# A change to a kernel

A Trainium2 kernel in raw Bass. Each change is traced through the code before it is run; then its result is given, and at the end why.

## The inputs

From the reference program:

~~~python
kernel_name = 'mk_xattn_ffn_d4_seqx_r4_135bb7'
~~~

The reference program's inputs, by name, type and shape:

~~~text
x: float32 [16, 112, 256]
ctx_1024: float32 [16, 375, 256]
mask_BxSxS2_bk1: bool [16, 112, 375]
mask_Bx1xS2_ik0: int32 [16, 1, 375]
L0_xattn_Wk: float32 [256, 256]
L0_xattn_bk: float32 [256]
L0_xattn_Wq: float32 [256, 256]
L0_xattn_bq: float32 [256]
L0_xattn_Wc: float32 [256, 256]
L0_xattn_bc: float32 [256]
L0_ffn_Wr: float32 [256, 8]
L0_ffn_W1: float32 [8, 256, 1024]
L0_ffn_b1: float32 [8, 1024]
L0_ffn_W2: float32 [8, 1024, 256]
L0_ffn_b2: float32 [8, 256]
L1_xattn_Wq: float32 [256, 16, 64]
L1_xattn_Wk: float32 [256, 16, 64]
L1_xattn_Wv: float32 [256, 16, 64]
L1_xattn_Wo: float32 [16, 64, 256]
L1_xattn_proj: float32 [128, 64]
L1_ffn_w1: float32 [8, 256, 128]
L1_ffn_b1: float32 [8, 128]
L1_ffn_w2: float32 [8, 128, 256]
L1_ffn_b2: float32 [8, 256]
L1_ffn_centroids: float32 [8, 256]
L1_ffn_w_route: float32 [8, 256]
L2_xattn_Wq: float32 [256, 1024]
L2_xattn_Wk: float32 [256, 1024]
L2_xattn_Wv: float32 [256, 1024]
L2_xattn_Wo: float32 [1024, 256]
L2_xattn_bo: float32 [256]
L2_ffn_rw1: float32 [256, 256]
L2_ffn_rb1: float32 [256]
L2_ffn_rw2: float32 [256, 8]
L2_ffn_rb2: float32 [8]
L2_ffn_ew1: float32 [8, 256, 512]
L2_ffn_eb1: float32 [8, 512]
L2_ffn_ew2: float32 [8, 512, 256]
L2_ffn_eb2: float32 [8, 256]
L3_xattn_Wq: float32 [256, 256]
L3_xattn_bq: float32 [256]
L3_xattn_Wk: float32 [256, 256]
L3_xattn_bk: float32 [256]
L3_xattn_Wv: float32 [256, 256]
L3_xattn_bv: float32 [256]
L3_xattn_Wo: float32 [256, 256]
L3_xattn_bo: float32 [256]
L3_ffn_Wg: float32 [256, 8]
L3_ffn_bg: float32 [8]
L3_ffn_W1: float32 [8, 256, 256]
L3_ffn_b1: float32 [8, 256]
L3_ffn_W2: float32 [8, 256, 256]
L3_ffn_b2: float32 [8, 256]
~~~

## The kernel

This version passes the check below. Parts that the changes do not touch are left out, as marked.

~~~python
from contextlib import ExitStack
import numpy as np
import concourse.bass as bass
from concourse import mybir
F32 = mybir.dt.float32
F16 = mybir.dt.float16
BF16 = mybir.dt.bfloat16
U32 = mybir.dt.uint32
ALU = mybir.AluOpType
ACT = mybir.ActivationFunctionType
AX = mybir.AxisListType
B, S, D = 16, 112, 256
SK, KT, KP = 375, 3, 125
DC = D // 128
H = 16
E = 8
GT = 4
G = B // GT
GW = GT * S
LN_EPS = 1e-5
HI, LO = 0, 1
PARTS = ((LO, HI), (HI, LO), (HI, HI))
WS = 64.0
# ... lines 24 to 34 left out
    def sb(self, name, shape, dt=F32):
        return self.stack.enter_context(self.nc.sbuf_tensor(f"{self.tag}_{name}", shape, dt))
# ... lines 37 to 40 left out
    def sem(self, name):
        self.sems.append(self.nc.alloc_semaphore(f"{self.tag}_{name}"))
        return self.sems[-1]
def wait_for(eng, sem, value):
    if not isinstance(value, int) or value > 0:
# ... lines 46 to 60 stand in the diff
                pool.wait_ge(blank, 1)
                pool.affine_select(out=ident[:, :], in_=ident[:, :], compare_op=ALU.not_equal, fill=1.0,
                                   base=0, pattern=[[-1, 128]], channel_multiplier=1).then_inc(made, 1)
                pool.iota(iota8[:, :], pattern=[[1, E]], base=0, channel_multiplier=0,
                          allow_small_or_imprecise_dtypes=True).then_inc(made, 1)
def layernorm_phase(nc, tag, X, XT, ident, xn=None, fetch=None, prepare=None, prepare_act=None, kept=None):
    ACT_ROWS = 10
    with ExitStack() as st:
# ... lines 69 to 75 left out
        xn = m.sb("xn", [S, B, D]) if xn is None else xn
# ... lines 77 to 79 left out
        act_rows, dve_rows, turned, evacuated = (m.sem(n) for n in ("act_rows", "dve_rows", "turned", "evac"))
        with nc.Block() as block:
            if fetch is not None:
                @block.sync
                def _(sp):
                    fetch(sp)
            if prepare is not None:
                @block.gpsimd
                def _(pool):
                    prepare(pool)
# ... lines 90 to 93 left out
            def _(dve):
                def statistics(g):
                    for b in range(g * GT, (g + 1) * GT):
                        dve.bn_stats(stats[:, b, :], X[:, b, :]).then_inc(stats_done, 1)
                def aggregate(g):
                    dve.wait_ge(stats_done, (g + 1) * GT)
                    for b in range(g * GT, (g + 1) * GT):
                        dve.bn_aggr(mean_var[:, b, :], stats[:, b, :]).then_inc(mv_done, 1)
                def invert(g):
                    dve.wait_ge(std_done, g + 1)
                    dve.reciprocal(rstd[:, g * GT:(g + 1) * GT], std[:, g * GT:(g + 1) * GT]).then_inc(rstd_done, 1)
                def shifts(g):
                    dve.wait_ge(rstd_done, g + 1)
                    dve.scalar_tensor_tensor(shift[:, g * GT:(g + 1) * GT], mean_var[:, g * GT:(g + 1) * GT, 0], -1.0,
                                             rstd[:, g * GT:(g + 1) * GT], ALU.mult, ALU.mult).then_inc(shift_done, 1)
# ... lines 109 to 134 left out
                def root(g):
                    act.wait_ge(mv_done, (g + 1) * GT)
                    act.activation(std[:, g * GT:(g + 1) * GT], mean_var[:, g * GT:(g + 1) * GT, 1], ACT.Sqrt,
                                   bias=eps[:, 0:1]).then_inc(std_done, 1)
# ... lines 139 to 170 left out
        self.X, self.XT, self.ident, self.xn, self.banks = X, XT, ident, rows, banks
# ... lines 172 to 177 left out
        self.rstd_done, self.shift_done, self.act_rows, self.dve_rows = (
            m.sem(n) for n in ("ln_rstd", "ln_shift", "ln_act_rows", "ln_dve_rows"))
        self.turned, self.act_taken, self.dve_taken = (m.sem(n) for n in ("ln_turned", "ln_act_taken", "ln_dve_taken"))
    def begin(self, dve):
        dve.memset(self.eps[:, :], LN_EPS).then_inc(self.eps_made, 1)
    def statistics(self, dve, g):
        for b in range(g * GT, (g + 1) * GT):
            dve.bn_stats(self.stats[:, b, :], self.X[:, b, :]).then_inc(self.stats_done, 1)
    def aggregate(self, dve, g):
        dve.wait_ge(self.stats_done, (g + 1) * GT)
        for b in range(g * GT, (g + 1) * GT):
            dve.bn_aggr(self.mean_var[:, b, :], self.stats[:, b, :]).then_inc(self.mv_done, 1)
    def invert(self, dve, g):
        dve.wait_ge(self.std_done, g + 1)
        dve.reciprocal(self.rstd[:, g * GT:(g + 1) * GT], self.std[:, g * GT:(g + 1) * GT]).then_inc(self.rstd_done, 1)
    def shifts(self, dve, g):
        dve.wait_ge(self.rstd_done, g + 1)
        dve.scalar_tensor_tensor(self.shift[:, g * GT:(g + 1) * GT], self.mean_var[:, g * GT:(g + 1) * GT, 0], -1.0,
                                 self.rstd[:, g * GT:(g + 1) * GT], ALU.mult, ALU.mult).then_inc(self.shift_done, 1)
    def normalise_dve(self, dve, g):
        dve.wait_ge(self.rstd_done, g + 1)
        for b in range(g * GT, (g + 1) * GT):
            dve.tensor_scalar(self.xn[:, b, :], self.X[:, b, :], self.mean_var[:, b, 0:1], self.rstd[:, b:b + 1],
                              ALU.subtract, ALU.mult).then_inc(self.dve_rows, 1)
    def take_dve(self, dve, g, c, place):
        dve.wait_ge(self.turned, place + 1)
        dve.tensor_copy(self.XT[:, c, g * GW:(g + 1) * GW], self.banks[g][c][:, 0:GW]).then_inc(self.dve_taken, 1)
    def begin_act(self, act):
        act.wait_ge(self.eps_made, 1)
        act.activation(self.warm[:, :], self.eps[:, :], ACT.Sqrt)
    def root(self, act, g):
        act.wait_ge(self.mv_done, (g + 1) * GT)
        act.activation(self.std[:, g * GT:(g + 1) * GT], self.mean_var[:, g * GT:(g + 1) * GT, 1], ACT.Sqrt,
                       bias=self.eps[:, 0:1]).then_inc(self.std_done, 1)
    def normalise_act(self, act, g):
        act.wait_ge(self.shift_done, g + 1)
        for b in range(g * GT, (g + 1) * GT):
            act.activation(self.xn[:, b, :], self.X[:, b, :], ACT.Identity, bias=self.shift[:, b:b + 1],
                           scale=self.rstd[:, b:b + 1]).then_inc(self.act_rows, 1)
    def take_act(self, act, g, c, place):
        act.wait_ge(self.turned, place + 1)
        act.copy(self.XT[:, c, g * GW:(g + 1) * GW], self.banks[g][c][:, 0:GW]).then_inc(self.act_taken, 1)
    def turn(self, pe, g, rows_done, count):
        pe.wait_ge(rows_done, count)
        for c in range(DC):
            for t in range(GT):
                mm = pe.transpose(self.banks[g][c][:, t * S:(t + 1) * S], self.xn[:, g * GT + t, c * 128:(c + 1) * 128],
                                  self.ident[0:S, 0:S])
            mm.then_inc(self.turned, 1)
# ... lines 227 to 230 left out
        self.ctxT, self.given = ctxT, {"k": Wk, "q": Wq, "v": Wv}
        self.v = m.sb("v", [128, 2, KT, inner])
        self.w16 = {w: m.sb(f"w{w}16", [128, 2, DC, inner], F16) for w in ("q", "k", "v")}
# ... lines 234 to 238 left out
        self.w_hi, self.w_split, self.kc_hi, self.kc_split = (m.sem(n) for n in ("w_hi", "w_split", "kc_hi", "kc_split"))
    def load_context(self, sp, b):
        sp.dma_start(self.kc[:, b % 2, :, :], self.ctxT[b].rearrange("(c p) s -> p c s", p=128)).then_inc(self.kc_in[b % 2], 16)
    def fetch(self, sp):
        for w in ("k", "q", "v"):
            sp.dma_start(self.staged[w], chunked(self.given[w])).then_inc(self.w_in[w], 16)
        for b in range(2):
            self.load_context(sp, b)
# ... lines 247 to 257 left out
    def high_context(self, act, b):
        act.wait_ge(self.kc_in[b], 16)
        act.copy(self.kc16[:, b, HI, :, :], self.kc[:, b, :, :]).then_inc(self.kc_hi, 1)
# ... lines 261 to 264 left out
def wide_attention_phase(nc, tag, X, XT, ident, given, Wo, bo, mask):
    HD, NP = 64, H // 2
    C = NP
    INNER = H * HD
    TURN, WEIGH = 2, 3
    NPAIR = B * NP
    FIRST, LAST = -9, NPAIR + WEIGH + 1
# ... lines 272 to 277 left out
        found = []
# ... lines 279 to 293 left out
        found = units_at(s)
# ... lines 295 to 297 left out
    number = {unit: n for n, unit in enumerate(order)}
    keys = {unit: n for n, unit in enumerate(u for u in order if u[0] == "k")}
    values = {unit: n for n, unit in enumerate(u for u in order if u[0] == "v")}
    queries = {unit: n for n, unit in enumerate(u for u in order if u[0] == "q")}
    with ExitStack() as st:
        m = Mem(nc, st, tag)
        v, kc, kc16, kc_in, kc_hi, kc_split = given.v, given.kc, given.kc16, given.kc_in, given.kc_hi, given.kc_split
        wq16, wk16, wv16 = (given.w16[w] for w in ("q", "k", "v"))
        wo16 = m.sb("wo16", [128, 2, C, D], F16)
        bo_bc = m.sb("bo_bc", [S, D])
        k16 = m.sb("k16", [128, 2, C, SK], F16)
        q16 = m.sb("q16", [128, 2, 2, C, GW], F16)
        mask_raw = m.sb("mask_raw", [S, 2, SK], mask.dtype)
# ... lines 311 to 313 left out
        wo = q16[:, 1, :, :, :].rearrange("p z c s -> p (z c s)").bitcast(F32)[:, 0:C * D].rearrange("p (c d) -> p c d", d=D)
        rest_in = m.sem("rest_in")
        mask_in = [m.sem(f"mask_in{i}") for i in range(2)]
        x_hi, x_split = m.sem("x_hi"), m.sem("x_split")
        projected = m.sem("projected")
        emptied = [m.sem(f"emptied{i}") for i in range(2)]
        k_hi, k_done, q_hi, q_done = (m.sem(n) for n in ("k_hi", "k_done", "q_hi", "q_done"))
        mask_made, scored, least_done, exp_done = (m.sem(n) for n in ("mask_made", "scored", "least", "exp_done"))
# ... lines 322 to 339 left out
        norm = Normalised(m, X, XT, ident, space[:, 0:B * D].rearrange("s (b d) -> s b d", d=D),
                          [[s_bank[:, c, :] for c in range(DC)], [t_bank[:, c, :] for c in range(DC)], y_bank,
                           [t_bank[:, c, :] for c in range(DC)]])
        def count(unit):
            return number[unit] // 2 + 1
        with nc.Block() as block:
# ... lines 346 to 367 left out
                def split_context(b):
                    pool.wait_ge(kc_hi, b + 1)
                    pool.tensor_tensor(kc16[:, b % 2, LO, :, :], kc[:, b % 2, :, :], kc16[:, b % 2, HI, :, :],
                                       ALU.subtract).then_inc(kc_split, 1)
# ... lines 372 to 392 left out
                def high_context(b):
                    act.wait_ge(kc_in[b % 2], 16 * (b // 2 + 1))
                    if b >= 2:
                        act.wait_ge(projected, number["v", b - 2, (2, 1)] + 1)
                    act.copy(kc16[:, b % 2, HI, :, :], kc[:, b % 2, :, :]).then_inc(kc_hi, 1)
# ... lines 398 to 505 left out
                def invert(p):
                    dve.wait_ge(exp_done, 2 * p + 2)
                    dve.reciprocal(inv[:, p % 4, :], total[:, p % 4, :]).then_inc(inverted, 1)
# ... lines 509 to 589 left out
            def _(pe):
# ... lines 591 to 642 left out
                def turn(p):
# ... lines 644 to 671 left out
                for s in steps:
# ... lines 673 to 678 left out
                    if s == -2:
                        pe.wait_ge(norm.act_taken, 4)
# ... lines 681 to 683 left out
                    if 0 <= s - TURN < NPAIR:
                        turn(s - TURN)
                    for unit in units_at(s):
# ... lines 687 to 693 stand in the diff
    VW = 2 * HD
    CONST_M, CONST_MASK = 32768.0, 65504.0
    KS = 48 + (2 if mask is not None else 0)
    KM = KS + 2
    SLOTS = ((HI, HI), (LO, HI), (HI, LO))
# ... lines 699 to 712 stand in the diff
            found += [("turn_n", b, 0)] if t == TURN_N else []
            found += [("out", b, 0)] if t == OUT else []
        return [u for u in found if u[0] == "v"] + [u for u in found if u[0] != "v"]
    order = [unit for s in range(FIRST, LAST + 1) for unit in units_at(s)]
    number = {unit: n for n, unit in enumerate(order)}
# ... lines 718 to 722 left out
    earlier = {use: shared[n - 3] for n, use in enumerate(shared) if n >= 3}
    with ExitStack() as st:
        m = Mem(nc, st, tag)
        wq = m.sb("wq", [128, DC, D])
        wk = m.sb("wk", [128, DC, D])
        wo = m.sb("wo", [128, DC, D])
        bqT = m.sb("bqT", [128, 2])
        bkT = m.sb("bkT", [128, 2])
        bo_bc = m.sb("bo_bc", [S, D])
        kc = m.sb("kc", [128, 3, DC, SK])
        kc16 = m.sb("kc16", [128, 4, 2, DC, SK], F16)
        wk16 = m.sb("wk16", [128, 2, DC, D], F16)
        const = m.sb("const", [2, GW], F16)
        k = m.sb("k", [128, 4, NP, SK], F16)
        q = m.sb("q", [128, 2, NP, GW], F16)
        values = m.sb("values", [KP, 2, KT, H, VW])
        ident16 = m.sb("ident16", [S, S], F16)
        if Wv is not None:
            wv = m.sb("wv", [128, DC, D])
            wv16 = m.sb("wv16", [128, 2, DC, D], F16)
            bvT = m.sb("bvT", [128, DC])
        else:
            v_in_sb = m.sb("v_in_sb", [KP, 2, KT, D])
        if mask is not None:
# ... lines 747 to 753 stand in the diff
        k_in = [m.sem(f"k_in{i}") for i in range(4)]
# ... lines 755 to 757 left out
        mask_in, mask_made = m.sem("mask_in"), m.sem("mask_made")
        projected, emptied = m.sem("projected"), m.sem("emptied")
        high_made, low_made, v_made = m.sem("high_made"), m.sem("low_made"), m.sem("v_made")
# ... lines 761 to 804 stand in the diff
        mx = m.sb("mx", [S, 2, H])
        m16 = m.sb("m16", [S, 2, 2, 2, NP], F16)
# ... lines 807 to 811 left out
        yT = m.sb("yT", [128, DC, S])
# ... lines 813 to 818 stand in the diff
                def stack_keys(b):
                    u = b % 4
                    sp.wait_ge(low_made, raw_number["k", b, 1] + 1)
                    if b >= 4:
                        sp.wait_ge(shifted, NP * (b - 3))
                    for r in range(2):
# ... lines 825 to 827 left out
                        if mask is not None:
                            if b == 0 and r == 0:
                                sp.wait_ge(mask_made, 1)
                            sp.dma_start(k[64 * r + 48:64 * r + 50, u, :, :],
                                         mask_row[b:2 * B:B, :].unsqueeze(1).to_broadcast([2, NP, SK])).then_inc(k_in[u], 16)
                def stack_queries(g, r):
                    sp.wait_ge(low_made, raw_number["q", g, r] + 1)
                    if g >= 2:
                        sp.wait_ge(shifted, NP * GT * (g - 1))
                    for i, (part, _) in enumerate(SLOTS):
                        sp.dma_start(q[64 * r + 16 * i:64 * r + 16 * i + 16, g % 2, :, :],
                                     q_parts[:, part, r, :]).then_inc(q_in[g % 2], 16)
                def stack_maxima(b):
                    g, t = divmod(b, GT)
                    sp.wait_ge(emptied, number["m", b, 0] + 1)
# ... lines 843 to 854 stand in the diff
                            load_values(sp, b)
# ... lines 856 to 861 left out
            def _(pool):
                def split(unit):
# ... lines 864 to 873 left out
                    pool.wait_ge(emptied, number[unit] + 1)
# ... lines 875 to 877 left out
                def split_context(b):
# ... lines 879 to 894 stand in the diff
                            if b >= 2:
                                pool.wait_ge(weighed, 4 * (b - 1))
# ... lines 897 to 904 stand in the diff
                def exponentiate(p):
# ... lines 906 to 908 left out
                    act.activation(PT[:, p % 4, :, :], pair_bank[slot["turned", p]][0:KP, :, 0:KT * S],
                                   ACT.Exp).then_inc(exp_done, 1)
                def high_context(b):
                    act.wait_ge(kc_in[b % 3], 16 * (b // 3 + 1))
                    if b >= 4:
                        act.wait_ge(projected, number[("v", b - 4, 2) if Wv is not None else ("k", b - 4, 1)] + 1)
                    act.copy(kc16[:, b % 4, HI, :, :], kc[:, b % 3, :, :]).then_inc(kc_hi, 1)
                def take_y(b):
                    act.wait_ge(weighed, 4 * b + 4)
                    if b >= 1:
                        act.wait_ge(projected, number["turn_y", b - 1, 0] + 1)
                    act.copy(y_sb[:, :, :], y_bank[:, 0:4 * S].rearrange("p (n s) -> p n s", s=S)).then_inc(y_out, 1)
                def evacuate(unit):
                    kind, b, c = unit
                    act.wait_ge(projected, number[unit] + 1)
                    if kind in "kq":
                        n = raw_number[unit]
# ... lines 926 to 931 stand in the diff
                        if b >= 2:
                            act.wait_ge(weighed, 4 * (b - 1))
                        act.mul(values[:, b % 2, c, :, 0:HD], p_bank[0:KP, 0:D].rearrange("p (h d) -> p h d", d=HD),
                                1.0 / WS).then_inc(emptied, 1)
                    elif kind == "m":
                        if b >= 2:
                            act.wait_ge(m_in[b % 2], 32 * (b // 2))
# ... lines 939 to 953 stand in the diff
                    if 0 <= p < NPAIR:
# ... lines 955 to 961 left out
            def _(dve):
# ... lines 963 to 967 left out
                def split_maxima(b):
                    most = mx[:, b % 2, :].rearrange("s (n r) -> s r n", r=2)
                    dve.wait_ge(max_done, NP * (b + 1))
                    dve.tensor_scalar(m16[:, b % 2, :, 0, :], most, -1.0 / CONST_M, None, ALU.mult).then_inc(split_hi, 1)
# ... lines 972 to 974 left out
                def normalise(b):
                    n = number["turn_y", b, 0]
                    heads = p_bank[0:S, :].rearrange("s (h d) -> s h d", d=VW)
                    dve.wait_ge(projected, n + 1)
                    dve.reciprocal(inv[:, :], heads[:, :, HD]).then_inc(inverted, 1)
                    dve.wait_ge(inverted, b + 1)
                    dve.tensor_tensor(yn[:, b % 2, :].rearrange("s (h d) -> s h d", d=HD), heads[:, :, 0:HD],
                                      inv[:, :].unsqueeze(2).to_broadcast([S, H, HD]), ALU.mult).then_inc(emptied, 1)
                def add_out(b):
# ... lines 984 to 998 stand in the diff
                        if s == 8 * b + 7:
# ... lines 1000 to 1006 stand in the diff
                        if kind == "out":
                            add_out(b)
                dve.wait_ge(emptied, len(order))
            @block.tensor
            def _(pe):
                def claim(use):
# ... lines 1013 to 1015 left out
                    return pair_bank[slot[use]]
                def score(p):
                    bank = claim(("score", p))
                    b, pair = divmod(p, NP)
# ... lines 1020 to 1025 stand in the diff
                            pe.wait_ge(q_in[g % 2], 16 * 2 * len(SLOTS) * (g // 2 + 1))
                    for r in range(2):
                        mm = pe.matmul(bank[0:S, r, 0:SK], q[64 * r:64 * r + KS, g % 2, pair, t * S:(t + 1) * S],
                                       k[64 * r:64 * r + KS, b % 4, pair, :], start=True, stop=True)
# ... lines 1030 to 1042 left out
                def weigh(n):
# ... lines 1044 to 1047 left out
                    if blk == 0:
                        if ctx is not None:
                            pe.wait_ge(v_made, b + 1)
                        else:
                            pe.wait_ge(emptied, number["v", b, 2] + 1)
# ... lines 1053 to 1061 left out
                def project(unit):
                    kind, b, c = unit
                    n = number[unit]
# ... lines 1065 to 1070 stand in the diff
                    elif kind == "k":
                        pe.wait_ge(w_split, 1)
                        pe.wait_ge(kc_split, b + 1)
                        for n, (x, z) in enumerate(PARTS):
                            for i in range(DC):
# ... lines 1076 to 1081 stand in the diff
                    elif kind == "v":
                        pe.wait_ge(w_split, 2)
                        for n, (x, z) in enumerate(PARTS):
                            for i in range(DC):
                                mm = pe.matmul(p_bank[0:KP, 0:D], kc16[:, b % 4, x, i, c * KP:(c + 1) * KP], wv16[:, z, i, :],
                                               start=n == i == 0, stop=(n, i) == (2, DC - 1))
                    elif kind == "m":
                        pe.wait_ge(split_done, b + 1)
                        if b == 0:
                            pe.wait_ge(ident_made, 1)
                        mm = pe.matmul(p_bank[0:32, 0:S], m16[:, b % 2, :, :, :].rearrange("s r i n -> s (r i n)"), ident16[:, :],
                                       start=True, stop=True)
                    elif kind == "turn_y":
                        pe.wait_ge(y_out, b + 1)
                        for blk in range(4):
                            mm = pe.transpose(p_bank[0:S, blk * 128:(blk + 1) * 128], y_sb[:, blk, :], ident[:, :])
                    elif kind == "turn_n":
# ... lines 1099 to 1109 stand in the diff
                    if 0 <= p < NPAIR:
                        score_turned(p)
# ... lines 1112 to 1115 left out
def linear_attention_phase(nc, tag, X, XT, ident, ctxT, Wq, Wk, projT, Wv, Wo):
    DH, M, EPS = 64, 128, 1e-3
    RATIO = 1.0 / float(np.sqrt(M))
    C = H // 2
    INNER = H * DH
# ... lines 1121 to 1125 left out
    LAST = SLOTS * (B - 1) + 36
    FEATURES_AT = {5: (0, 0), 7: (0, 1), 9: (0, 2), 10: (1, 0), 12: (1, 1), 14: (1, 2)}
    VALUES_AT = {8: (0, 0), 9: (1, 0), 11: (2, 0), 12: (0, 1), 13: (1, 1), 15: (2, 1)}
    def units_at(s):
        found = []
# ... lines 1131 to 1148 left out
    place, position, holder, before = {}, 0, {}, {}
# ... lines 1150 to 1158 left out
    with ExitStack() as st:
        m = Mem(nc, st, tag)
        wq16 = m.sb("wq16", [128, 2, DC, INNER], F16)
        wk16 = m.sb("wk16", [128, 2, DC, INNER], F16)
        wv16 = m.sb("wv16", [128, 2, DC, INNER], F16)
        wo = m.sb("wo", [128, C, D])
# ... lines 1165 to 1171 left out
        wk_in, w_in, rest_in = m.sem("wk_in"), m.sem("w_in"), m.sem("rest_in")
        wk_hi, wk_split, w_hi, w_split = (m.sem(n) for n in ("wk_hi", "wk_split", "w_hi", "w_split"))
# ... lines 1174 to 1176 left out
        projected = {kind: m.sem(f"{kind}_made") for kind in ("k", "features", "v", "q", "qf")}
        k_hi, k_done, q_hi, q_done, v_hi, v_done = (m.sem(n) for n in ("k_hi", "k_done", "q_hi", "q_done", "v_hi", "v_done"))
        f_evac, f_hi, f_low, qp_done, ones_made = (m.sem(n) for n in ("f_evac", "f_hi", "f_low", "qp_done", "ones"))
# ... lines 1180 to 1195 left out
        def load_context(sp, b):
            sp.dma_start(kc[:, b % 2, :, :], ctxT[b].rearrange("(c p) s -> p c s", p=128)).then_inc(kc_in[b % 2], 16)
# ... lines 1198 to 1228 left out
            def _(sp):
                for b in range(2, B):
                    sp.wait_ge(kc_split, b - 1)
                    load_context(sp, b)
            @block.gpsimd
            def _(pool):
                def split_context(b):
                    pool.wait_ge(kc_hi, b + 1)
                    pool.tensor_tensor(kc16[:, b % 2, LO, :, :], kc[:, b % 2, :, :], kc16[:, b % 2, HI, :, :],
                                       ALU.subtract).then_inc(kc_split, 1)
# ... lines 1239 to 1269 left out
                def high_context(b):
                    act.wait_ge(kc_in[b % 2], 16 * (b // 2 + 1))
                    if b >= 2:
                        act.wait_ge(projected["v"], vals["v", b - 2, (2, 1)] + 1)
                    act.copy(kc16[:, b % 2, HI, :, :], kc[:, b % 2, :, :]).then_inc(kc_hi, 1)
# ... lines 1275 to 1572 left out
def dense_ffn_phase(nc, tag, X, XT, gates, ident, W1, W2, b1, b2, Wr, cent, following):
    F = 128
# ... lines 1575 to 1593 left out
        def fetch(sp):
            sp.dma_start(cn[:, :], cent).then_inc(small_in, 16)
            sp.dma_start(wr[:, :, E:LW], chunked(Wr)).then_inc(small_in, 16)
            sp.dma_start(b2s[:, :], b2).then_inc(small_in, 16)
            sp.dma_start(w1[:, :, :, :], W1.rearrange("e (c p) f -> p e c f", p=128)).then_inc(w_in, 16)
            sp.dma_start(w2[:, :, :], W2.rearrange("e p f -> p e f")).then_inc(w_in, 16)
            sp.dma_start(b1s[:, :, :], b1).then_inc(w_in, 16)
# ... lines 1601 to 1604 left out
        both = m.sb("both", [S, B, LW])
# ... lines 1606 to 1633 left out
            def _(sp):
                following.fetch(sp)
# ... lines 1636 to 1829 left out
        self.kind = kind
# ... lines 1831 to 1836 left out
        self.before = m.sb("before", [S, S], F16)
        self.ones = m.sb("ones", [S, S], F16)
        self.edges = m.sb("edges", [S, B * S // 128])
        self.index = m.sb("index", [S, self.tiles])
# ... lines 1841 to 1844 left out
        self.blank, self.made = m.sem("blank"), m.sem("made")
# ... lines 1846 to 1924 left out
    def fetch(self, sp):
        sp.dma_start(self.bias[:, :], self.b12).then_inc(self.bias_in, 16)
        for n in range(self.RING):
            self.load(sp, n)
# ... lines 1929 to 1953 left out
def route_phase(nc, tag, X, XT, ident, iota8, r, w, xnd, biasd, Wr, xn, x2, bias=None, rw1=None, rb1=None):
    kind = r.kind
# ... lines 1956 to 1961 left out
        weights_in, logits_done, link, hid, hid_evac, xn_stored = (
            m.sem(n) for n in ("weights_in", "logits_done", "link", "hid", "hid_evac", "xn_stored"))
# ... lines 1964 to 2003 left out
            def _(pool):
                for i, g in enumerate((1, 3)):
                    low_parts(pool, g).then_inc(x2_low[1], 1)
                r.constants(pool)
# ... lines 2008 to 2080 left out
def experts_phase(nc, tag, X, XT, ident, r, w, xnd, ytd, func, xn=None, out=None):
    K, NT, F, FC = r.K, r.tiles, w.F, w.FC
# ... lines 2083 to 2115 left out
        ident16, ones16, warm = m.sb("ident16", [128, 128], F16), m.sb("ones16", [128, 128], F16), m.sb("warm", [128, 1])
# ... lines 2117 to 2488 left out
def build(nc, a, out, stop=8):
    with ExitStack() as st:
        m = Mem(nc, st, "all")
        X = m.sb("X", [S, B, D])
        XT = m.sb("XT", [128, DC, B * S])
        gates = m.sb("gates", [S, E, B])
        ident = m.sb("ident", [128, 128])
        iota8 = m.sb("iota8", [128, E])
# ... lines 2497 to 2503 stand in the diff
                w = Weights(nc, Mem(nc, st2, f"w{t}"), W1, W2, b12, F)
                with ExitStack() as st3:
                    xn = w.rows_space() if F == 1024 else Mem(nc, st2 if add_xn else st3, f"x{t}").sb("xn", [S, B, D])
                    x2 = w.parts_space() if F == 1024 else Mem(nc, st3, f"y{t}").sb("x2", [S, B, 2, D], F16)
                    route_phase(nc, f"q{t}", X, XT, ident, iota8, r, w, xnd, biasd, Wr, xn, x2, bias=bias, rw1=rw1, rb1=rb1)
# ... lines 2509 to 2515 stand in the diff
        def sub2():
            linear_attention_phase(nc, "a2", X, XT, ident, a["ctxT"], a["L1_Wq"], a["L1_Wk"], a["L1_projT"],
# ... lines 2518 to 2526 left out
        def sub6():
            narrow_attention_phase(nc, "a6", X, XT, ident, a["ctxT"], a["L3_Wq"], a["L3_Wk"], a["L3_xattn_Wo"],
                                   a["L3_xattn_bo"], a["L3_bq"], a["L3_bk"], Wv=a["L3_xattn_Wv"], bv=a["L3_bv"],
                                   mask=a["mask_Bx1xS2_ik0"])
# ... lines 2531 to 2578 left out
~~~

## The check

Each version is built for the chip and then run in the instruction-level simulator with its race detector on. The run must end, and the outputs must be finite and agree with the reference within bounds. A version can fail by a data race, a semaphore race, a deadlock, NaN or inf, wrong values, a read of memory that it has not written, or a refusal by the build. The simulator fills memory that was never written with NaN and refuses most reads of bytes that still belong to an earlier tile.

## Change 1, to the kernel above

~~~diff
--- before.py
+++ after.py
@@ -46,15 +46,11 @@
         eng.wait_ge(sem, value)
 def chunked(w):
     return w.rearrange("(c p) m -> p c m", p=128)
-def load_phase(nc, x, X, ident, iota8):
+def load_phase(nc, ident, iota8):
     with ExitStack() as st:
         m = Mem(nc, st, "load")
-        x_in, blank, made = m.sem("x_in"), m.sem("blank"), m.sem("made")
+        blank, made = m.sem("blank"), m.sem("made")
         with nc.Block() as block:
-            @block.sync
-            def _(sp):
-                sp.dma_start(X[:, :, :], x.rearrange("b s d -> s b d")).then_inc(x_in, 16)
-                sp.wait_ge(x_in, 16)
             @block.gpsimd
             def _(pool):
                 pool.memset(ident[:, :], 0.0).then_inc(blank, 1)
@@ -687,7 +683,7 @@
                         project(unit)
                     if 0 <= s - WEIGH < NPAIR:
                         weigh(s - WEIGH)
-def narrow_attention_phase(nc, tag, X, XT, ident, ctxT, Wq, Wk, Wo, bo, bq, bk, ctx=None, Wv=None, bv=None, mask=None):
+def narrow_attention_phase(nc, tag, X, XT, ident, ctxT, Wq, Wk, Wo, bo, bq, bk, ctx=None, Wv=None, bv=None, mask=None, x=None):
     HD, NP = 16, H // 2
     LAG = 13
     NPAIR = B * NP
@@ -699,14 +695,16 @@
     N_STACK = 2 * len(SLOTS) + (2 if mask is not None else 0)
     N_CONST = 2 * (2 if mask is not None else 1)
     FIRST, LAST = -29, 8 * (B - 1) + LAG + 13
+    RAMP = [("k", 0, 0), ("k", 0, 1), ("k", 1, 0), ("k", 1, 1), ("q", 0, 0), ("q", 0, 1)]
     K_AT, Q_AT, V_AT, M_AT = (-16, -12), (-29, -21), (5, 6, 11), 9
     TURN_Y, TURN_N, OUT = LAG + 9, LAG + 10, LAG + 13
     def units_at(s):
-        found = [("w", 0, 0)] if s == FIRST and bv is not None else []
+        found = [("w", 0, 0)] if s == FIRST + 8 and bv is not None else []
+        found += [RAMP[s - FIRST]] if s - FIRST < len(RAMP) else []
         for b in range(B):
             t = s - 8 * b
-            found += [("k", b, K_AT.index(t))] if t in K_AT else []
-            found += [("q", b // GT, Q_AT.index(t))] if t in Q_AT and b % GT == 0 else []
+            found += [("k", b, K_AT.index(t))] if t in K_AT and b >= 2 else []
+            found += [("q", b // GT, Q_AT.index(t))] if t in Q_AT and b % GT == 0 and b > 0 else []
             found += [("v", b, V_AT.index(t))] if t in V_AT and Wv is not None else []
             found += [("m", b, 0)] if t == M_AT else []
             found += [("turn_y", b, 0)] if t == TURN_Y else []
@@ -747,7 +745,9 @@
             mask_raw = m.sb("mask_raw", [2 * B, SK], mask.dtype)
             mask_row = m.sb("mask_row", [2 * B, SK], F16)
             mask_const = m.sb("mask_const", [2, GW], F16)
-        weights_in, ident_made, bias_scaled = (m.sem(n) for n in ("weights_in", "ident_made", "bias_scaled"))
+        wk_in, wq_in, rest_in, ident_made, bias_scaled = (
+            m.sem(n) for n in ("wk_in", "wq_in", "rest_in", "ident_made", "bias_scaled"))
+        x_in = [m.sem(f"x_in{g}") for g in range(G)]
         const_made, const_in, ones_made = (m.sem(n) for n in ("const_made", "const_in", "ones_made"))
         w_hi, w_split, kc_hi, kc_split = (m.sem(n) for n in ("w_hi", "w_split", "kc_hi", "kc_split"))
         kc_in = [m.sem(f"kc_in{i}") for i in range(3)]
@@ -761,44 +761,11 @@
         scored, max_done, split_hi, split_done = (m.sem(n) for n in ("scored", "max_done", "split_hi", "split_done"))
         shifted, exp_done, weighed, y_out = (m.sem(n) for n in ("shifted", "exp_done", "weighed", "y_out"))
         inverted, biased = m.sem("inverted"), m.sem("biased")
-        n_weights = 6 + (2 if Wv is not None else 0)
+        N_REST = 2 + (2 if Wv is not None else 0)
         def load_context(sp, b):
             sp.dma_start(kc[:, b % 3, :, :], ctxT[b].rearrange("(c p) s -> p c s", p=128)).then_inc(kc_in[b % 3], 16)
         def load_values(sp, b):
             sp.dma_start(v_in_sb[:, b % 2, :, :], ctx[b].rearrange("(j p) d -> p j d", p=KP)).then_inc(v_in[b % 2], 16)
-        def fetch(sp):
-            sp.dma_start(wk[:, :, :], chunked(Wk)).then_inc(weights_in, 16)
-            sp.dma_start(bkT[:, :], bk).then_inc(weights_in, 16)
-            sp.dma_start(wq[:, :, :], chunked(Wq)).then_inc(weights_in, 16)
-            sp.dma_start(bqT[:, :], bq).then_inc(weights_in, 16)
-            sp.dma_start(wo[:, :, :], chunked(Wo)).then_inc(weights_in, 16)
-            sp.dma_start(bo_bc[:, :], bo.unsqueeze(0).to_broadcast([S, D])).then_inc(weights_in, 16)
-            if Wv is not None:
-                sp.dma_start(wv[:, :, :], chunked(Wv)).then_inc(weights_in, 16)
-                sp.dma_start(bvT[:, :], bv).then_inc(weights_in, 16)
-            if mask is not None:
-                for i in range(2):
-                    sp.dma_start(mask_raw[i * B:(i + 1) * B, :], mask.rearrange("b o s -> b (o s)")).then_inc(mask_in, 16)
-            for b in range(3):
-                load_context(sp, b)
-            if ctx is not None:
-                for b in range(2):
-                    load_values(sp, b)
-            for r in range(2):
-                sp.wait_ge(const_made, 1)
-                sp.dma_start(k[64 * r + KS:64 * r + KM, :, :, :].rearrange("p u n s -> p (u n) s"),
-                             const[:, 0:SK].unsqueeze(1).to_broadcast([2, 4 * NP, SK])).then_inc(const_in, 16)
-            if mask is not None:
-                for r in range(2):
-                    sp.wait_ge(const_made, 2)
-                    sp.dma_start(q[64 * r + 48:64 * r + 50, :, :, :].rearrange("p u n s -> p (u n) s"),
-                                 mask_const[:, :].unsqueeze(1).to_broadcast([2, 2 * NP, GW])).then_inc(const_in, 16)
-        def prepare(pool):
-            pool.memset(const[:, :], CONST_M).then_inc(const_made, 1)
-            if mask is not None:
-                pool.memset(mask_const[:, :], CONST_MASK).then_inc(const_made, 1)
-            pool.memset(values[:, :, :, :, HD:VW], 1.0).then_inc(ones_made, 1)
-        layernorm_phase(nc, tag + "n", X, XT, ident, fetch=fetch, prepare=prepare)
         raw = m.sb("raw", [128, 2, GW])
         k_parts = m.sb("k_parts", [128, 2, 2, 2, SK], F16)
         q_parts = m.sb("q_parts", [128, 2, 2, GW], F16)
@@ -813,6 +780,8 @@
         two_banks = lambda name: m.stack.enter_context(nc.psum_tensor(f"{tag}_{name}", [128, 2, 512], F32))
         pair_bank = [two_banks(f"pair{i}") for i in range(3)]
         y_bank, p_bank = m.bank("y"), m.bank("p")
+        norm = Normalised(m, X, XT, ident, m.sb("xn", [S, B, D]),
+                          [[pair_bank[g % 3][:, c, :] for c in range(DC)] for g in range(G)])
         with nc.Block() as block:
             @block.sync
             def _(sp):
@@ -843,12 +812,54 @@
                     for r in range(2):
                         sp.dma_start(q[64 * r + KS:64 * r + KM, g % 2, :, t * S:(t + 1) * S],
                                      mT[16 * r:16 * r + 16, b % 2, :]).then_inc(m_in[b % 2], 16)
+                def load_x(g):
+                    if x is not None:
+                        sp.dma_start(X[:, g * GT:(g + 1) * GT, :],
+                                     x.rearrange("b s d -> s b d")[:, g * GT:(g + 1) * GT, :]).then_inc(x_in[g], 16)
+                load_x(0)
+                sp.dma_start(wk[:, :, :], chunked(Wk)).then_inc(wk_in, 16)
+                sp.dma_start(bkT[:, :], bk).then_inc(wk_in, 16)
+                load_context(sp, 0)
+                for g in range(1, G):
+                    load_x(g)
+                load_context(sp, 1)
+                sp.dma_start(wq[:, :, :], chunked(Wq)).then_inc(wq_in, 16)
+                sp.dma_start(bqT[:, :], bq).then_inc(wq_in, 16)
+                if mask is not None:
+                    for i in range(2):
+                        sp.dma_start(mask_raw[i * B:(i + 1) * B, :], mask.rearrange("b o s -> b (o s)")).then_inc(mask_in, 16)
+                for r in range(2):
+                    sp.wait_ge(const_made, 1)
+                    sp.dma_start(k[64 * r + KS:64 * r + KM, :, :, :].rearrange("p u n s -> p (u n) s"),
+                                 const[:, 0:SK].unsqueeze(1).to_broadcast([2, 4 * NP, SK])).then_inc(const_in, 16)
+                if mask is not None:
+                    for r in range(2):
+                        sp.wait_ge(const_made, 2)
+                        sp.dma_start(q[64 * r + 48:64 * r + 50, :, :, :].rearrange("p u n s -> p (u n) s"),
+                                     mask_const[:, :].unsqueeze(1).to_broadcast([2, 2 * NP, GW])).then_inc(const_in, 16)
                 for s in steps:
+                    if s == FIRST + 2:
+                        stack_keys(0)
+                    if s == FIRST + 4:
+                        stack_keys(1)
+                    if s == FIRST + 6:
+                        stack_queries(0, 0)
+                        stack_queries(0, 1)
+                    if s == FIRST + 8:
+                        sp.dma_start(wo[:, :, :], chunked(Wo)).then_inc(rest_in, 16)
+                        sp.dma_start(bo_bc[:, :], bo.unsqueeze(0).to_broadcast([S, D])).then_inc(rest_in, 16)
+                        if Wv is not None:
+                            sp.dma_start(wv[:, :, :], chunked(Wv)).then_inc(rest_in, 16)
+                            sp.dma_start(bvT[:, :], bv).then_inc(rest_in, 16)
+                        load_context(sp, 2)
+                        if ctx is not None:
+                            for b in range(2):
+                                load_values(sp, b)
                     for b in range(B):
                         t = s - 8 * b
-                        if t == -11:
+                        if t == -11 and b >= 2:
                             stack_keys(b)
-                        if t in (-22, -14) and b % GT == 0:
+                        if t in (-22, -14) and b % GT == 0 and b > 0:
                             stack_queries(b // GT, (t + 22) // 8)
                         if t == -6 and ctx is not None and b >= 2:
                             sp.wait_ge(v_made, b - 1)
@@ -879,16 +890,23 @@
                     pool.wait_ge(kc_hi, b + 1)
                     pool.tensor_tensor(kc16[:, b % 4, LO, :, :], kc[:, b % 3, :, :], kc16[:, b % 4, HI, :, :],
                                        ALU.subtract).then_inc(kc_split, 1)
+                pool.memset(const[:, :], CONST_M).then_inc(const_made, 1)
+                if mask is not None:
+                    pool.memset(mask_const[:, :], CONST_MASK).then_inc(const_made, 1)
+                pool.memset(values[:, :, :, :, HD:VW], 1.0).then_inc(ones_made, 1)
                 split_context(0)
-                pool.wait_ge(weights_in, 16 * n_weights)
-                pool.tensor_scalar(bqT[:, :], bqT[:, :], float(HD) ** -0.5, None, ALU.mult).then_inc(bias_scaled, 1)
                 for s in steps:
+                    if s == FIRST + 1:
+                        split_context(1)
+                    if s == FIRST + 3:
+                        pool.wait_ge(wq_in, 32)
+                        pool.tensor_scalar(bqT[:, :], bqT[:, :], float(HD) ** -0.5, None, ALU.mult).then_inc(bias_scaled, 1)
                     for unit in units_at(s):
                         if unit[0] in "kq":
                             split(unit)
                     for b in range(B):
                         t = s - 8 * b
-                        if t == -19 and b >= 1:
+                        if t == -19 and b >= 2:
                             split_context(b)
                         if t == 8 and ctx is not None:
                             pool.wait_ge(v_in[b % 2], 16 * (b // 2 + 1))
@@ -897,8 +915,10 @@
                             pool.tensor_copy(values[:, b % 2, :, :, 0:HD],
                                              v_in_sb[:, b % 2, :, :].rearrange("p j (h d) -> p j h d", d=HD)).then_inc(v_made, 1)
                         if t == 16:
+                            if b == 0:
+                                pool.wait_ge(rest_in, 16 * N_REST)
                             if bv is not None and b == 0:
-                                pool.wait_ge(emptied, 1)
+                                pool.wait_ge(emptied, number["w", 0, 0] + 1)
                             pool.tensor_tensor(X[:, b, :], X[:, b, :], bo_bc[:, :], ALU.add).then_inc(biased, 1)
             @block.scalar
             def _(act):
@@ -926,6 +946,8 @@
                         width, bias, by = (SK, bkT, 1.0 / WS) if kind == "k" else (GW, bqT, float(HD) ** -0.5)
                         if n >= 2:
                             act.wait_ge(low_made, n - 1)
+                        if kind == "q":
+                            act.wait_ge(bias_scaled, 1)
                         act.activation(raw[:, n % 2, 0:width], p_bank[:, 0:width], ACT.Identity,
                                        bias=bias[:, c:c + 1], scale=by).then_inc(emptied, 1)
                     elif kind == "v":
@@ -939,15 +961,36 @@
                         act.copy(mT[:, b % 2, :], p_bank[0:32, 0:S]).then_inc(emptied, 1)
                     else:
                         act.copy(yT[:, :, :], p_bank[:, 0:DC * S].rearrange("p (c s) -> p c s", s=S)).then_inc(emptied, 1)
+                norm.begin_act(act)
+                act.wait_ge(wk_in, 32)
+                act.mul(wk16[:, HI, :, :], wk[:, :, :], WS).then_inc(w_hi, 1)
                 high_context(0)
-                act.wait_ge(weights_in, 16 * n_weights)
-                act.mul(wk16[:, HI, :, :], wk[:, :, :], WS).then_inc(w_hi, 1)
-                if Wv is not None:
-                    act.mul(wv16[:, HI, :, :], wv[:, :, :], WS).then_inc(w_hi, 1)
-                act.wait_ge(bias_scaled, 1)
-                act.wait_ge(ones_made, 1)
                 for s in steps:
-                    for b in range(1, B):
+                    if s == FIRST:
+                        norm.root(act, 0)
+                    if s == FIRST + 1:
+                        high_context(1)
+                        norm.root(act, 1)
+                        norm.normalise_act(act, 0)
+                    if s == FIRST + 2:
+                        norm.root(act, 2)
+                        norm.normalise_act(act, 1)
+                        norm.take_act(act, 0, 0, 0)
+                        norm.take_act(act, 0, 1, 1)
+                        norm.root(act, 3)
+                    if s == FIRST + 5:
+                        norm.take_act(act, 1, 0, 2)
+                        norm.take_act(act, 1, 1, 3)
+                    if s == FIRST + 6:
+                        norm.take_act(act, 2, 0, 4)
+                    if s == FIRST + 7:
+                        norm.take_act(act, 3, 0, 6)
+                    if s == FIRST + 10 and Wv is not None:
+                        act.wait_ge(rest_in, 16 * N_REST)
+                        act.mul(wv16[:, HI, :, :], wv[:, :, :], WS).then_inc(w_hi, 1)
+                    if s == FIRST + 11:
+                        act.wait_ge(ones_made, 1)
+                    for b in range(2, B):
                         if s == 8 * b - 20:
                             high_context(b)
                     p = s - LAG
@@ -984,15 +1027,41 @@
                     dve.wait_ge(projected, number["out", b, 0] + 1)
                     dve.wait_ge(biased, b + 1)
                     dve.tensor_tensor(X[:, b, :], p_bank[0:S, 0:D], X[:, b, :], ALU.add).then_inc(emptied, 1)
-                for i, w, w16 in ((0, wk, wk16),) + (((1, wv, wv16),) if Wv is not None else ()):
+                def low_weight(i, w, w16):
                     dve.wait_ge(w_hi, i + 1)
                     dve.scalar_tensor_tensor(w16[:, LO, :, :], w[:, :, :], WS, w16[:, HI, :, :], ALU.mult,
                                              ALU.subtract).then_inc(w_split, 1)
-                dve.tensor_copy(ident16[:, :], ident[0:S, 0:S]).then_inc(ident_made, 1)
-                if mask is not None:
-                    dve.wait_ge(mask_in, 32)
-                    dve.tensor_scalar(mask_row[:, :], mask_raw[:, :], 0, -CONST_MASK, ALU.is_equal, ALU.mult).then_inc(mask_made, 1)
+                def statistics(g):
+                    if x is not None:
+                        dve.wait_ge(x_in[g], 16)
+                    norm.statistics(dve, g)
+                norm.begin(dve)
+                statistics(0)
+                norm.aggregate(dve, 0)
+                low_weight(0, wk, wk16)
                 for s in steps:
+                    if FIRST + 1 <= s <= FIRST + 3:
+                        g = s - FIRST
+                        statistics(g)
+                        norm.invert(dve, g - 1)
+                        norm.aggregate(dve, g)
+                        norm.shifts(dve, g - 1)
+                    if s == FIRST + 2 and mask is not None:
+                        dve.wait_ge(mask_in, 32)
+                        dve.tensor_scalar(mask_row[:, :], mask_raw[:, :], 0, -CONST_MASK, ALU.is_equal,
+                                          ALU.mult).then_inc(mask_made, 1)
+                    if s == FIRST + 4:
+                        norm.normalise_dve(dve, 2)
+                    if s == FIRST + 5:
+                        norm.invert(dve, 3)
+                        norm.normalise_dve(dve, 3)
+                    if s == FIRST + 6:
+                        norm.take_dve(dve, 2, 1, 5)
+                    if s == FIRST + 7:
+                        norm.take_dve(dve, 3, 1, 7)
+                        dve.tensor_copy(ident16[:, :], ident[0:S, 0:S]).then_inc(ident_made, 1)
+                    if s == FIRST + 10 and Wv is not None:
+                        low_weight(1, wv, wv16)
                     if 0 <= s < NPAIR:
                         maximum(s)
                     for b in range(B):
@@ -1000,7 +1069,7 @@
                             split_maxima(b)
                     for kind, b, _ in units_at(s):
                         if kind == "w":
-                            dve.wait_ge(projected, 1)
+                            dve.wait_ge(projected, number["w", 0, 0] + 1)
                             dve.tensor_tensor(bo_bc[:, :], p_bank[0:S, 0:D], bo_bc[:, :], ALU.add).then_inc(emptied, 1)
                         if kind == "turn_y":
                             normalise(b)
@@ -1020,6 +1089,8 @@
                     g, t = divmod(b, GT)
                     if p == 0:
                         pe.wait_ge(const_in, 16 * N_CONST)
+                        pe.wait_ge(norm.act_taken, 6)
+                        pe.wait_ge(norm.dve_taken, 2)
                     if pair == 0:
                         pe.wait_ge(k_in[b % 4], 16 * N_STACK * (b // 4 + 1))
                         if t == 0:
@@ -1065,6 +1136,7 @@
                     if n >= 1:
                         pe.wait_ge(emptied, n)
                     if kind == "w":
+                        pe.wait_ge(rest_in, 16 * N_REST)
                         for i in range(DC):
                             mm = pe.matmul(p_bank[0:S, 0:D], bvT[:, i:i + 1].to_broadcast([128, S]), wo[:, i, :],
                                            start=i == 0, stop=i == DC - 1)
@@ -1076,6 +1148,10 @@
                                 mm = pe.matmul(p_bank[:, 0:SK], wk16[:, z, i, c * 128:(c + 1) * 128], kc16[:, b % 4, x, i, :],
                                                start=n == i == 0, stop=(n, i) == (2, DC - 1))
                     elif kind == "q":
+                        pe.wait_ge(wq_in, 32)
+                        pe.wait_ge(norm.act_taken, 2 if b == 0 else 6)
+                        if b > 0:
+                            pe.wait_ge(norm.dve_taken, 2)
                         for i in range(DC):
                             mm = pe.matmul(p_bank[:, 0:GW], wq[:, i, c * 128:(c + 1) * 128], XT[:, i, b * GW:(b + 1) * GW],
                                            start=i == 0, stop=i == DC - 1)
@@ -1099,11 +1175,19 @@
                         for i in range(DC):
                             mm = pe.transpose(p_bank[:, i * S:(i + 1) * S], yn[:, b % 2, i * 128:(i + 1) * 128], ident[0:S, 0:S])
                     else:
+                        pe.wait_ge(rest_in, 16 * N_REST)
                         for i in range(DC):
                             mm = pe.matmul(p_bank[0:S, 0:D], yT[:, i, :], wo[:, i, :], start=i == 0, stop=i == DC - 1)
                     mm.then_inc(projected, 1)
-                pe.wait_ge(weights_in, 16 * n_weights)
                 for s in steps:
+                    if s == FIRST + 2:
+                        norm.turn(pe, 0, norm.act_rows, GT)
+                    if s == FIRST + 4:
+                        norm.turn(pe, 1, norm.act_rows, 2 * GT)
+                    if s == FIRST + 6:
+                        norm.turn(pe, 2, norm.dve_rows, GT)
+                        pe.wait_ge(norm.act_taken, 2)
+                        norm.turn(pe, 3, norm.dve_rows, 2 * GT)
                     p = s - LAG
                     if 0 <= s < NPAIR:
                         score(s)
@@ -2497,7 +2581,7 @@
         xnd = nc.dram_tensor("rows", (B * S, 2 * D), F16, kind="Internal").ap()
         biasd = nc.dram_tensor("bias_parts", (2, E * (512 + D)), F16, kind="Internal").ap()
         ytd = nc.dram_tensor("expert_rows", (2 * B * S + 1 + 128 * (2 * B * S // 128 + E - 1), D), F32, kind="Internal").ap()
-        load_phase(nc, a["x"], X, ident, iota8)
+        load_phase(nc, ident, iota8)
         def sparse_ffn(t, kind, W1, W2, b12, F, func, Wr, bias=None, add_xn=False, rw1=None, rb1=None, out=None):
             with ExitStack() as st2:
                 r = Route(Mem(nc, st2, f"r{t}"), kind)
@@ -2509,7 +2593,7 @@
                 experts_phase(nc, f"f{t}", X, XT, ident, r, w, xnd, ytd, func, xn=xn if add_xn else None, out=out)
         def sub0():
             narrow_attention_phase(nc, "a0", X, XT, ident, a["ctxT"], a["L0_WqT"], a["L0_WkT"], a["L0_WcT"],
-                                   a["L0_xattn_bc"], a["L0_bq"], a["L0_bk"], ctx=a["ctx_1024"])
+                                   a["L0_xattn_bc"], a["L0_bq"], a["L0_bk"], ctx=a["ctx_1024"], x=a["x"])
         def sub1():
             sparse_ffn(1, "prob", a["L0_ffn_W1"], a["L0_ffn_W2"], a["L0_b12"], 1024, ACT.Gelu,
                        a["L0_ffn_Wr"])
~~~

### Trace

1. Hunks in order.
- `load_phase` loses the X load and `x_in`.
- `narrow_attention_phase` gains `x`.
- `RAMP` puts k00, k01, k10, k11, q00, q01 at s = -29..-24, and "w" moves to -21.
- `weights_in` splits into `wk_in`, `wq_in`, `rest_in`; `x_in[g]` is new.
- `fetch`, `prepare` and `layernorm_phase` are removed.
- `norm` is built on `pair_bank[g % 3]` with a new `xn`.
- SP: loads and early stacks.
- Pool: memsets, `split_context(1)` at -28, bias scaling at -26, `rest_in` wait.
- ACT: `bias_scaled` wait in the q evacuation, norm steps, `wv16`.
- DVE: norm steps, mask, `ident16`, low weights.
- PE: new waits and turns.
- `build` passes `x` to a0.

2. Unit numbers. k00..q01 are 0..5. "w" is 6 in a6 (s = -21). k(2,0) falls at 16-16 = 0, q(1,0) at 32-29 = 3. `project` waits `emptied >= n` and every unit adds one, so the chain stays serial. `raw_number` is defined in lines left out; k and q units come first, so it is taken as 0..5.

3. SBUF space. The old `xn` lived before `raw`, `k_parts` and the rest were allocated; it now coexists with them and adds 16·256·4 = 16384 bytes, plus small statistics. Visible a6 buffers per partition: X 16384, XT 14336, wq/wk/wo/wv 8192, bo_bc 1024, kc 9000, kc16 12000, wk16/wv16 4096, const and mask_const 1792, k 24000, q 14336, values 12288, mask 2250 at most, raw 3584, k_parts 6000, q_parts 3584, xn 16384. That is about 150 KB. PT, y_sb and yn are unprinted, and about 60 KB remains below 208 KiB. PSUM stays at 6 + 2 banks.

4. Deadlock in the ramp? In ACT, PE and DVE the new code precedes the unit handling of the same step; the ACT evacuation call itself is left out and taken as last in the step.
- DVE: stats0, aggregate0, `low_weight(0)` needs `w_hi` 1, which ACT gives after `wk_in` 32.
- s=-29: ACT root0 (mv_done 4), then evacuates k00; PE needs `w_split` 1 and `kc_split` 1, both available.
- s=-28: DVE stats1, invert0, aggregate1, shifts0. ACT root1 (mv_done 8), normalise0 (shift_done 1), evacuates k01. Pool runs `split_context(1)` after `kc_hi` 2, which ACT issues first.
- s=-27: DVE stats2, invert1, aggregate2, shifts1. ACT root2 (12), normalise1, then takes wait `turned` 1 and 2. PE has projected k01 (needs `emptied` 1) and turns group 0 on `act_rows` 4. ACT root3 needs mv_done 16: DVE passes `mask_in` 32 (SP issues it before any wait), stats3, invert2 (std_done 3, already given), aggregate3. It resolves.
- s=-25: PE turn 1 on `act_rows` 8; q00 needs `act_taken` 2, given at -27.
- s=-23: turns 2 and 3 on `dve_rows` 4 and 8, given by DVE at -25 and -24.
No cycle forms.

5. "w" unit in a6. PE waits `rest_in` 64. SP issues those loads after `stack_queries(0, 1)`, which waits `low_made` 6. Pool's splits need only `emptied` 6 and, possibly, `k_in` for reuse of `k_parts`, which SP posts at -27 and -25 after `low_made` 2 and 4. The evacuation of q00 at -25 needs `bias_scaled`, which Pool posts at -26 after splitting k10 and `wq_in` 32. All of this precedes unit 6. The counts are 2 DMAs each for `wk_in` and `wq_in`, and N_REST = 2 or 4 for `rest_in`, each waited in full.

6. PSUM banks of the norm. Group 3 reuses `pair_bank[0]`; `pe.wait_ge(norm.act_taken, 2)` covers both takes of group 0. For group 2, ACT reads bank c=0 after `turned` 5 while PE writes c=1, and DVE reads c=1 after `turned` 6: different banks. ACT makes 2+2+1+1 = 6 takes and DVE 2, matching the waits in `score(0)` before any pair bank is rewritten. Queries for b > 0 wait for the same totals before reading XT.

7. `shifts(dve, 2)` is issued at -26 and never consumed. `normalise_dve(2)` waits `rstd_done` 3; invert3 makes it 4 for group 3. `mean_var` reads follow `mv_done` through root, `std_done` and `rstd_done`. `eps` reaches root behind `eps_made`.

8. X. In a0 DVE waits `x_in[g]`; ACT's reads follow through `shift_done`. Pool writes `X[:, b, :]` at t = 16, and the barrier that put all norm reads before it is gone. What orders Pool's write to X[0] after ACT's `normalise_act(0)` read? Pool's split of k01 waits `emptied` 2, posted by ACT after normalise0; k10 covers normalise1. For groups 2 and 3 (b ≥ 8, s ≥ 80), Pool has by then waited on `emptied` for q(1,0), whose projection waited `dve_taken` 2, downstream of `dve_rows` 8. DVE's statistics reads precede these through `mv_done`. Ordered.

9. Waits lost with `weights_in`. `bkT` is read by ACT after `wk_in` 32. `bqT` follows `bias_scaled`. `wo` and `bvT` have PE waits. `bo_bc` in DVE's "w" follows `projected` 7, which follows `rest_in`; Pool waits both `rest_in` and `emptied` 7. `wv` for DVE follows `w_hi` 2, behind ACT's `rest_in` wait. `w_hi` 1 is consumed before the second increment, since that follows projections needing `w_split` 1.

10. `ones_made`. ACT waits at -18; `weigh` depends on ACT's later `exp_done` or `emptied`. Pool's `tensor_copy` into `values[..., 0:HD]` touches columns disjoint from the memset.

11. `kc` and `kc16`. Context 2 loads at -21 into unused slot 2; `high_context(2)` at -4 waits `kc_in[2]` 16. The SP reload line for b ≥ 3 is left out. `load_values` for 0 and 1 precede Pool's `v_in` wait at s = 8.

12. Early stacks. `stack_keys(0)` waits `low_made` 2 and `mask_made` (DVE at -27). Reuse of `k_parts` and `q_parts` is guarded in `split`, whose lines are left out. With two key slots, k(2) reuses slot 0 at s = 0, and q(1,0) at s = 3 reuses the query parts. `const_in` is waited at p = 0. SP's `low_made` waits for the old positions b ≥ 2 are unchanged.

13. Semaphore `emptied` is incremented by ACT and DVE; the DVE increment for "w" is number 7, reachable only after `projected` 7, which needs `emptied` 6. `turned`, `act_rows` and `dve_rows` each have one producer. The number of semaphores in the phase grows by about 17; the allocation total cannot be formed from the printed lines.

14. No printed line yields a fault. The riskiest new access is Pool's write to `X[:, b, :]` against the norm reads, closed through `emptied` and `pe.wait_ge(norm.dve_taken, 2)`; next is the reuse of `pair_bank[0]`, closed by `act_taken` 2. Residual risk lies in the unprinted `split`, `claim` and space. The forecast is a pass.

Verdict before the run: it passes the check (chance of passing: 66 in 100).

### Result

The version passed the check. It also gave the right result on a Trainium2 chip.

## Why change 1 passed

A near version failed with a data race:

~~~text
PsumBankConflict: PSUM bank conflict (core 0): DVE READ(a6_p) and the earlier Activation READ(a6_p) both use PSUM bank 7, partitions 0-31, and nothing orders them: the earlier instruction is Activation instruction #2328 and engine DVE is only synchronized with Activation instructions through #2325.
Prior Instruction I-44344 : ACT Activation wait:S[a6_bias_scaled]>=1 out=[dt.float32@a6_raw_set+448:[[896, 128], [1, 448]]] in=[dt.float32@a6_p_set:[[512, 128], [1, 448]], dt.float32@a6_bqT_set+1:[[2, 128], [1, 1]], 0.25, 0] func=ActivationFunctionType.Identity  update:S[a6_emptied]++1
[cut]
~~~

From that version to this one:

~~~diff
--- before.py
+++ after.py
@@ -1070,5 +1070,5 @@
                     for kind, b, _ in units_at(s):
                         if kind == "w":
-                            dve.wait_ge(projected, 1)
+                            dve.wait_ge(projected, number["w", 0, 0] + 1)
                             dve.tensor_tensor(bo_bc[:, :], p_bank[0:S, 0:D], bo_bc[:, :], ALU.add).then_inc(emptied, 1)
                         if kind == "turn_y":
~~~

The weakest place is the "w" unit in a6. The change moves it from `FIRST` to `FIRST + 8`, behind the six `RAMP` units, so its number goes from 0 to 6. All units project into the single `p_bank`, and DVE adds the "w" result to `bo_bc`. Rule, from the code: a reader of `p_bank` for unit n waits for `projected >= n + 1`, because `project` posts one increment per unit and first waits `emptied >= n`. The line `dve.wait_ge(projected, number["w", 0, 0] + 1)` waits for 7. That count follows `emptied` 6, which ACT posts when it has evacuated q01.

The near version kept `dve.wait_ge(projected, 1)`, which k00 meets at s = -29. DVE then read `a6_p` with no order against I-44344, the ACT evacuation into `a6_raw` with bias `bqT` column 1, that is q01. The message reports two reads of bank 7, partitions 0-31, with DVE synchronized only through #2325 against #2328. The Trainium skill, page "PSUM — Partial Sum Buffer", states that a ScalarE read and a VectorE read of one bank and quadrant collide on trn2. DVE could also have added a query projection into `bo_bc` (not run). Before the change the constant 1 was right, since "w" was unit 0.

The trace in hindsight. Steps 2 and 9 decided it: "w" is unit 6, and DVE's add "follows `projected` 7"; step 13 tied that to `emptied` 6. Step 14 ranked Pool's write to X as riskiest, while the near version broke at this `p_bank` read, which the trace closed through the `projected` and `emptied` counts without naming the bank conflict. Steps 2, 3, 4, 5, 11, 12 and 13 rested on left-out lines: `raw_number`, unprinted buffers, the place of the evacuation call, `split`, the context reload and the semaphore total. The pass settles space, semaphore allocation and those guards for the schedule run.

To carry over. When a change reorders units that share one PSUM bank and a counting semaphore, recompute every literal wait count that encoded a unit's old position, on each engine that waits on that semaphore.
